# Rescheduling the per-image front end: paired stage-1 matmul groups, the basis product moved to GpSimd, and a reordered VectorE and TensorE software pipeline

A Trainium2 kernel in raw Bass, reviewed for correctness before it was run.

## The reference

~~~python
import numpy as np
import jax
import jax.numpy as jnp
def _softmax(x, axis=-1):
    return jax.nn.softmax(x, axis=axis)
def _gelu(x):
    return jax.nn.gelu(x, approximate=True)
def _silu(x):
    return jax.nn.silu(x)
def _sigmoid(x):
    return jax.nn.sigmoid(x)
def _layernorm(x, axis=-1, eps=1e-05):
    m = jnp.mean(x, axis=axis, keepdims=True)
    v = jnp.var(x, axis=axis, keepdims=True)
    return (x - m) / jnp.sqrt(v + eps)
def _scatter_add(tgt, idx, src, axis=0):
    return tgt.at[idx].add(src)
def _segment_sum(src, seg, n):
    return jax.ops.segment_sum(src, seg, n)
kernel_name = 'mk_conv_seq_d2_conv_nchw64_r2_2a6a9c'
def setup_inputs(seed: int=0):
    np.random.seed(seed)
    _w = jnp.asarray
    def _rec_inputs():
        import jax
        import jax.numpy as jnp
        _gk = jax.random.key(seed)
        x = -0.000125 + 0.9999 * jax.random.normal(jax.random.fold_in(_gk, 1), (8, 32, 128, 128), jnp.float32)
        return x
    x = _rec_inputs()
    def _L0_conv_setup():
        import jax, jax.numpy as jnp
        import numpy as np
        K = 3
        D = 1
        G = 8
        BN_EPS = 1e-05
        key = jax.random.key(seed)
        ks = jax.random.split(key, 8)
        N, C, H, W = (8, 32, 128, 128)
        k2 = K * K
        x = jax.random.normal(ks[0], (N, C, H, W), jnp.float32)
        conv_w = jax.random.normal(ks[1], (G * k2, C), jnp.float32) * (2.0 / C) ** 0.5
        bn_gamma = jnp.ones((G * k2,), jnp.float32)
        bn_beta = jnp.zeros((G * k2,), jnp.float32)
        bn_mean = jax.random.normal(ks[2], (G * k2,), jnp.float32) * 0.01
        bn_var = jax.random.uniform(ks[3], (G * k2,), jnp.float32, 0.5, 1.5)
        lamb_l = jax.random.normal(ks[4], (C,), jnp.float32) * 0.1
        lamb_h = jax.random.normal(ks[5], (C,), jnp.float32) * 0.1
        inside_all = jax.random.normal(ks[6], (C, 1, 1), jnp.float32) * 0.1
        return {'x': x, 'conv_w': conv_w, 'bn_gamma': bn_gamma, 'bn_beta': bn_beta, 'bn_mean': bn_mean, 'bn_var': bn_var, 'lamb_l': lamb_l, 'lamb_h': lamb_h, 'inside_all': inside_all}
    _L0_conv_all = _L0_conv_setup()
    _L0_conv_in = {k: v for k, v in _L0_conv_all.items() if k in ('conv_w', 'bn_gamma', 'bn_beta', 'bn_mean', 'bn_var', 'lamb_l', 'lamb_h', 'inside_all')}
    del _L0_conv_all
    def _L1_conv_setup():
        import jax, jax.numpy as jnp
        import numpy as np
        from jax import lax
        CUTOFF = 0.25
        SIGMA = 1.0
        RADIUS = 4
        def _gauss_kernel(sigma=SIGMA, radius=RADIUS):
            x = np.arange(-radius, radius + 1, dtype=np.float32)
            k = np.exp(-0.5 * (x / sigma) ** 2)
            return jnp.asarray(k / k.sum())
        def _blur_axis(x, axis, kernel):
            r = (kernel.shape[0] - 1) // 2
            pad = [(0, 0)] * x.ndim
            pad[axis] = (r, r)
            xp = jnp.pad(x, pad, mode='edge')
            out = jnp.zeros_like(x)
            for i in range(kernel.shape[0]):
                out = out + kernel[i] * lax.slice_in_dim(xp, i, i + x.shape[axis], axis=axis)
            return out
        def gaussian_smoothing_4d(x):
            k = _gauss_kernel().astype(x.dtype)
            for ax in range(4):
                x = _blur_axis(x, ax, k)
            return x
        def dht_2d(x):
            return (jnp.fft.fftn(x, axes=(2, 3)).real - jnp.fft.fftn(jnp.flip(x, axis=(2, 3)), axes=(2, 3)).imag).astype(x.dtype)
        def _neg_k(a):
            return jnp.roll(jnp.flip(a, axis=(-2, -1)), shift=(1, 1), axis=(-2, -1))
        def compl_mul2d(x1, x2):
            x1n, x2n = (_neg_k(x1), _neg_k(x2))
            e = lambda a, b: jnp.einsum('bixy,ioxy->boxy', a, b)
            return 0.5 * (e(x1, x2) - e(x1n, x2n) + e(x1, x2n) + e(x1n, x2))
        key = jax.random.key(seed)
        k1, k2 = jax.random.split(key)
        B, Cin, Cout, H, W, M1, M2 = (16, 32, 32, 64, 64, 20, 20)
        x = jax.random.normal(k1, (B, Cin, H, W), dtype=jnp.float32)
        scale = 1.0 / (Cin * Cout)
        w1 = scale * jax.random.uniform(k2, (Cin, Cout, M1, M2), dtype=jnp.float32)
        return {'x': x, 'w1': w1}
    _L1_conv_all = _L1_conv_setup()
    _L1_conv_in = {k: v for k, v in _L1_conv_all.items() if k in ('w1',)}
    del _L1_conv_all
    return {'x': x, 'L0_conv_conv_w': _L0_conv_in['conv_w'], 'L0_conv_bn_gamma': _L0_conv_in['bn_gamma'], 'L0_conv_bn_beta': _L0_conv_in['bn_beta'], 'L0_conv_bn_mean': _L0_conv_in['bn_mean'], 'L0_conv_bn_var': _L0_conv_in['bn_var'], 'L0_conv_lamb_l': _L0_conv_in['lamb_l'], 'L0_conv_lamb_h': _L0_conv_in['lamb_h'], 'L0_conv_inside_all': _L0_conv_in['inside_all'], 'L1_conv_w1': _L1_conv_in['w1']}
def reference(x, L0_conv_conv_w, L0_conv_bn_gamma, L0_conv_bn_beta, L0_conv_bn_mean, L0_conv_bn_var, L0_conv_lamb_l, L0_conv_lamb_h, L0_conv_inside_all, L1_conv_w1):
    import jax
    import jax.numpy as jnp
    def _L0_conv_ref(x, conv_w, bn_gamma, bn_beta, bn_mean, bn_var, lamb_l, lamb_h, inside_all):
        import jax, jax.numpy as jnp
        import numpy as np
        K = 3
        D = 1
        G = 8
        BN_EPS = 1e-05
        N, C, H, W = x.shape
        k2 = K * K
        pooled = x.mean(axis=(2, 3))
        lf = pooled @ conv_w.T
        lf = (lf - bn_mean) * (bn_gamma / jnp.sqrt(bn_var + BN_EPS)) + bn_beta
        lf = jnp.tanh(lf).reshape(N, G, 1, k2, 1)
        p = D * (K - 1) // 2
        xp = jnp.pad(x, ((0, 0), (0, 0), (p, p), (p, p)), mode='reflect')
        patches = jnp.stack([xp[:, :, i * D:i * D + H, j * D:j * D + W] for i in range(K) for j in range(K)], axis=2)
        xu = patches.reshape(N, G, C // G, k2, H * W)
        low_part = jnp.sum(xu * lf, axis=3).reshape(N, C, H, W)
        gap = x.mean(axis=(2, 3), keepdims=True)
        out_low = (low_part * (inside_all + 1.0) - inside_all * gap) * lamb_l[None, :, None, None]
        out_high = x * (lamb_h[None, :, None, None] + 1.0)
        return out_low + out_high
    def _L1_conv_ref(x, w1):
        import jax, jax.numpy as jnp
        import numpy as np
        from jax import lax
        CUTOFF = 0.25
        SIGMA = 1.0
        RADIUS = 4
        def _gauss_kernel(sigma=SIGMA, radius=RADIUS):
            x = np.arange(-radius, radius + 1, dtype=np.float32)
            k = np.exp(-0.5 * (x / sigma) ** 2)
            return jnp.asarray(k / k.sum())
        def _blur_axis(x, axis, kernel):
            r = (kernel.shape[0] - 1) // 2
            pad = [(0, 0)] * x.ndim
            pad[axis] = (r, r)
            xp = jnp.pad(x, pad, mode='edge')
            out = jnp.zeros_like(x)
            for i in range(kernel.shape[0]):
                out = out + kernel[i] * lax.slice_in_dim(xp, i, i + x.shape[axis], axis=axis)
            return out
        def gaussian_smoothing_4d(x):
            k = _gauss_kernel().astype(x.dtype)
            for ax in range(4):
                x = _blur_axis(x, ax, k)
            return x
        def dht_2d(x):
            return (jnp.fft.fftn(x, axes=(2, 3)).real - jnp.fft.fftn(jnp.flip(x, axis=(2, 3)), axes=(2, 3)).imag).astype(x.dtype)
        def _neg_k(a):
            return jnp.roll(jnp.flip(a, axis=(-2, -1)), shift=(1, 1), axis=(-2, -1))
        def compl_mul2d(x1, x2):
            x1n, x2n = (_neg_k(x1), _neg_k(x2))
            e = lambda a, b: jnp.einsum('bixy,ioxy->boxy', a, b)
            return 0.5 * (e(x1, x2) - e(x1n, x2n) + e(x1, x2n) + e(x1n, x2))
        B, _, H, W = x.shape
        Cout, M1, M2 = (w1.shape[1], w1.shape[2], w1.shape[3])
        x_ht = dht_2d(x)
        out_ht = jnp.zeros((B, Cout, H, W), dtype=x.dtype)
        out_ht = out_ht.at[:, :, :M1, :M2].set(compl_mul2d(x_ht[:, :, :M1, :M2], w1))
        y = dht_2d(out_ht) / (H * W)
        y = gaussian_smoothing_4d(y)
        freqs = jnp.fft.fftfreq(W)
        mask = (jnp.abs(freqs) <= CUTOFF).astype(y.dtype)
        return y * mask
    def _gn(v, G=32, eps=1e-05):
        B_, C_, H_, W_ = v.shape
        g = v.reshape(B_, G, C_ // G, H_, W_)
        m = jnp.mean(g, axis=(2, 3, 4), keepdims=True)
        s = jnp.var(g, axis=(2, 3, 4), keepdims=True)
        return ((g - m) / jnp.sqrt(s + eps)).reshape(v.shape)
    def _ln_c(v, eps=1e-06):
        m = jnp.mean(v, axis=1, keepdims=True)
        s = jnp.var(v, axis=1, keepdims=True)
        return (v - m) / jnp.sqrt(s + eps)
    def _ln_t(v, eps=1e-05):
        m = jnp.mean(v, axis=-1, keepdims=True)
        s = jnp.var(v, axis=-1, keepdims=True)
        return (v - m) / jnp.sqrt(s + eps)
    def _to_tokens(v):
        B_, C_, H_, W_ = v.shape
        return v.reshape(B_, C_, H_ * W_).transpose(0, 2, 1)
    def _from_tokens(t, like):
        B_, C_, H_, W_ = like.shape
        return t.transpose(0, 2, 1).reshape(B_, C_, H_, W_)
    x = _L0_conv_ref(x, L0_conv_conv_w, L0_conv_bn_gamma, L0_conv_bn_beta, L0_conv_bn_mean, L0_conv_bn_var, L0_conv_lamb_l, L0_conv_lamb_h, L0_conv_inside_all)
    x = _L1_conv_ref(x, L1_conv_w1)
    return x
_drawn_inputs = setup_inputs
def setup_inputs(seed=0):
    import zlib
    import numpy as np
    out = dict(_drawn_inputs(seed))
    spreads = {'L0_conv_bn_gamma': (1.0, 0.6), 'L0_conv_bn_beta': (0.0, 0.443)}
    factors = {'L0_conv_conv_w': 73.255,
     'L0_conv_bn_mean': 138.973,
     'L0_conv_bn_var': 200.0,
     'L0_conv_inside_all': 8.0}
    for name, (base, spread) in spreads.items():
        noise = np.random.default_rng([zlib.crc32(name.encode()), seed]).standard_normal(out[name].shape)
        drawn = base * np.exp(spread * noise) if base else spread * noise
        out[name] = jnp.asarray(drawn.astype(out[name].dtype))
    for name, factor in factors.items():
        out[name] = (out[name] * factor).astype(out[name].dtype)
    return out
~~~

## The kernel before

This version passed the check below.

Parts that the change does not touch are left out, as marked.

~~~python
from contextlib import ExitStack
import numpy as np
import concourse.bass as bass
from concourse import mybir
N, C, H = 8, 32, 128
MODES = 20
GROUPS, TAPS = 8, 9
J, Q, S = 4, 3, 2
SQ = S * Q
IDX = SQ + 2
FN = 32
YC = 2 * FN
KT = TAPS + 1
KROWS = GROUPS * TAPS + 2
KPAD = 80
PLANE = SQ * MODES
NB1 = MODES + 1
WIDE = SQ * NB1
ND, NA, NB = 2 * WIDE, 3 * SQ * 8, 4 * WIDE
NTAB = ND + NA + NB
NTERM = 9
NROW = NB
TROWS = 32 + KT
HALF = 33
NW = 2 * HALF
NF = MODES + 1
TRIPLES = 12
BPAD = 32
REACH = 4
LOWER = 12
EARLY = 2
SUMMED = 5
FRONT = EARLY + 1
LATE = N - EARLY + 2
O_LT = 0
O_RU = 2 * YC
O_BAS = O_RU + 4 * FN
O_BT = O_BAS + 384
O_TW = O_BT + N * N
O_LH = O_TW + NW
O_TURN = O_LH + 3 * H
NC128 = O_TURN + S * Q * C + 14
P_A, P_B = 0, C
P_ONE = 2 * C
P_GAMMA, P_BETA, P_MEAN, P_VAR = (P_ONE + 1 + i for i in range(4))
P_PICK = P_VAR + 1
NPAR = P_PICK + 64
# ... lines 48 to 64 left out
def constants():
# ... lines 66 to 145 left out
    for s in range(S):
        for q in range(Q):
            at = O_TURN + (s * Q + (q if s == 0 else Q - 1 - q)) * C
            wide[q * C:(q + 1) * C, at:at + C] = blur_matrix(C).T[:, order]
    table = np.zeros((2, KT, J, NROW), np.float32)
    table[0, :, :, :ND + NA], table[1] = taps[:, :, :ND + NA], taps[:, :, ND + NA:]
    return wide, table.reshape(2, KT, -1)
def hartley_conv_kernel(nc, x, wide, taps_table, params, conv_wt, mix_w, out):
    fp32 = mybir.dt.float32
    ALU = mybir.AluOpType
    ACT = mybir.ActivationFunctionType
    AX = mybir.AxisListType
    UNITS = 2
    HC = C // 2
    G1 = 8
    NG1 = C // G1
    def view(ap, *dims):
        return bass.AP(tensor=ap.tensor, offset=ap.offset, ap=[ap.ap[0], *[list(d) for d in dims]])
# ... lines 164 to 166 left out
    with ctx:
        def sb(name, shape):
            return ctx.enter_context(nc.sbuf_tensor(name, shape, fp32))
        def sem(name):
            return ctx.enter_context(nc.semaphore(name))
        x_ring = sb("x_ring", [128, 2, C // 2, 2, H])
        k_wide = sb("k_wide", [128, NC128])
        table = sb("table", [TROWS, J * NROW])
        par = sb("par", [KPAD, NPAR])
# ... lines 176 to 183 left out
        kb = sb("kb", [64, 2, C])
        prod_a = sb("prod_a", [128, 3 * SQ, 8])
        coef_a = sb("coef_a", [128, 3 * SQ])
        terms = sb("terms", [128, NTERM, WIDE])
        parts = sb("parts", [128, 2, 2, Q * MODES])
        spread = sb("spread", [128, N, PLANE])
        acc = sb("acc", [128, N, PLANE])
        idle = sb("idle", [128, 256])
# ... lines 192 to 197 left out
        ps = ctx.enter_context(nc.psum_tensor("ps", [128, 8, 512], fp32))
        consts_in, params_in, table_in, rest_in = map(
            sem, ("consts_in", "params_in", "table_in", "rest_in"))
        weights_in = sem("weights_in")
        x_in = [sem(f"x_in{i}") for i in range(2 * NG1)]
        idle_ready, basis_in = sem("idle_ready"), sem("basis_in")
        s1_done, y_ready, s2_done, data_out = map(sem, ("s1_done", "y_ready", "s2_done", "data_out"))
        setup, root_done, gains_done, lf_done, tanh_done, scaled, picked, kb_done = map(
            sem, ("setup", "root_done", "gains_done", "lf_done", "tanh_done", "scaled", "picked", "kb_done"))
        coef_done, coef_used, f_step, parts_done, spread_done, acc_done, last_share = map(
            sem, ("coef_done", "coef_used", "f_step", "parts_done", "spread_done", "acc_done", "last_share"))
        zeroed, mixin_dve, mixin_act, mixin_pool, mix_done, mixed_act, mixed_dve, fixed = map(
            sem, ("zeroed", "mixin_dve", "mixin_act", "mixin_pool", "mix_done", "mixed_act", "mixed_dve", "fixed"))
        gaps_zero, turned, modes_act, modes_dve, t_done, cols_act, cols_dve = map(
            sem, ("gaps_zero", "turned", "modes_act", "modes_dve", "t_done", "cols_act", "cols_dve"))
        f_done, rows_act, rows_dve = map(sem, ("f_done", "rows_act", "rows_dve"))
        out_done = [sem(f"out_done{i}") for i in range(2)]
        B_DATA, B_LF, B_COEF = 4, 5, 6
        B_T, B_F = 3, (5, 6, 7)
        B_IDLE = 3
        B_TURN, B_MIX_A, B_MIX_B = 1, 0, (0, 7, 0)
        F_LINKS = 7
        WPART = S * Q * MODES // 8
        def const(offset, *dims):
            return view(k_wide[:, offset:offset + 1], *dims)
        block = ctx.enter_context(nc.Block())
        CHUNKS = [(s, r, 6 if s == 0 else 5) for s in range(3) for r in range(2)]
        PLACED = (1, 1, 2, 2, 3, 3)
        ROUND = 3
        SHARE = blur_matrix(N)
        def row_bank(n, k):
            return B_F[k % 2] if n < EARLY else B_F[k % 3]
        def row_bank_before(n, k):
            for back in range(n * 6 + k - 1, -1, -1):
                if row_bank(back // 6, back % 6) == row_bank(n, k):
                    return back // 6, back % 6
        def modes_kept_act(n):
            return 2 * (n + 1) if n < EARLY else EARLY + n + 1
        def modes_kept_dve(n):
            return max(n + 1 - EARLY, 0)
# ... lines 238 to 241 left out
        def mixed_slot(n):
            return n if n < EARLY else n + 1
        def raw_slot(m):
            return EARLY if m == SUMMED else FRONT + LATE - N + m
        def shares(n):
            return [m for m in range(SUMMED, N) if SHARE[n, m]]
        def fixes(n):
            return sum(len(shares(k)) for k in range(n + 1))
        @block.sync
        def _(sp):
            row_pairs = x.rearrange("n (k g) h w -> n k (g h w)", g=2).rearrange("n k (q e) -> n q k e", e=2 * H)
            def load(n, g):
                u = n % 2
                if n >= 2:
                    sp.wait_ge(s1_done, (n - 2) * NG1 + g + 1)
                cut = slice(g * G1 // 2, (g + 1) * G1 // 2)
                sp.dma_start(x_ring[:, u, cut, :, :].rearrange("q k r w -> q k (r w)"), row_pairs[n, :, cut, :]
                             ).then_inc(x_in[u * NG1 + g], 16)
            def load_table(part):
                sp.dma_start(table[32 * part:32 * part + KT, :], taps_table[part]).then_inc(table_in, 16)
            def load_weights(piece):
                cut = slice(piece * WPART, (piece + 1) * WPART)
                sp.dma_start(w_sb[:, cut, :], mix_w[:, cut, :]).then_inc(weights_in, 16)
            sp.dma_start(k_wide[:, 0:O_BAS], wide[:, 0:O_BAS]).then_inc(consts_in, 16)
            for g in range(NG1):
                load(0, g)
            sp.dma_start(par[:, :], params).then_inc(params_in, 16)
            sp.dma_start(conv_sb[:, :], conv_wt).then_inc(params_in, 16)
            for part in range(2):
                load_table(part)
            for g in range(NG1):
                load(1, g)
            sp.dma_start(k_wide[:, O_BAS:O_TW], wide[:, O_BAS:O_TW]).then_inc(basis_in, 16)
            for n in range(2, N):
                for g in range(NG1):
                    load(n, g)
                    if n in (3, 4):
                        load_weights((n - 3) * NG1 + g)
                if n == 5:
                    sp.dma_start(k_wide[:, O_TW:], wide[:, O_TW:]).then_inc(rest_in, 16)
            by_pair = out.rearrange("n (k g) h w -> n k (g h w)", g=2).rearrange("n k (q e) -> n q k e", e=2 * H)
            for n in range(N):
                for s in range(3):
                    sp.wait_ge(rows_act, n * ROUND + PLACED[2 * s])
                    sp.wait_ge(rows_dve, n * ROUND + PLACED[2 * s])
                    sp.dma_start(by_pair[n, :, s:HC:3, :],
                                 rows[:, n % 2, s:HC:3, :, :].rearrange("q k r w -> q k (r w)")
                                 ).then_inc(out_done[n % 2], 16)
            for u in range(2):
                sp.wait_ge(out_done[u], 48 * (N // 2))
        @block.tensor
        def _(pe):
            def keep_busy(count, bank=0):
                for _ in range(count):
                    nc.tensor.matmul(ps[:, bank, 0:256], idle[:, 0:128], idle[:, :], start=True, stop=True)
            def stage1(n, g):
                u = n % 2
                pe.wait_ge(x_in[u * NG1 + g], n // 2 * 16 + 16)
                if n and g % 2 == 0:
                    pe.wait_ge(y_ready, (n - 1) * UNITS + g // 2 + 1)
                size = G1 // 2 * 64
                for r in range(2):
                    for side in range(2):
                        for odd in range(2):
                            half = slice(odd * 64, odd * 64 + 64)
                            last = nc.tensor.matmul(
                                ps[side * 64:side * 64 + 64, g // 2 * 2 + odd, g % 2 * size:(g % 2 + 1) * size],
                                k_wide[half, O_LT + r * YC:O_LT + (r + 1) * YC],
                                view(x_ring[half, u, g * G1 // 2, r, side * 64:side * 64 + 1], (2 * H, G1 // 2), (1, 64)),
                                start=(r == 0), stop=(r == 1))
                last.then_inc(s1_done, 1)
            def stage2(n):
                pe.wait_ge(y_ready, (n + 1) * UNITS)
                if n:
                    pe.wait_ge(data_out, n)
                for part in range(2):
                    for side in range(2):
                        for j in range(J):
                            last = nc.tensor.matmul(
                                ps[32 * j:32 * j + 32, B_DATA, part * C * IDX:(part + 1) * C * IDX],
                                const(O_RU + (part * 2 + side) * FN, (1, FN)),
                                view(y_sb[:, n % 2, 0, side, j * IDX:j * IDX + 1], (YC, C), (1, IDX)),
                                start=(side == 0), stop=(side == 1))
                last.then_inc(s2_done, 1)
            def filter_logits(n):
                if n == 0:
                    pe.wait_ge(params_in, 32)
                else:
                    pe.wait_ge(kb_done, n)
                pe.wait_ge(data_out, n + 1)
                nc.tensor.matmul(ps[0:GROUPS * TAPS, B_LF, 0:1], conv_sb[:, :], data[0:C, n % 2, 0, 0, 0:1],
                                 start=True, stop=True).then_inc(lf_done, 1)
            def pick_taps(n):
                pe.wait_ge(scaled, n + 1)
                nc.tensor.matmul(ps[0:64, B_LF, C:2 * C], par[0:KROWS, P_PICK:P_PICK + 64], tap_scaled[0:KROWS, n % 2, :],
                                 start=True, stop=True).then_inc(picked, 1)
            def coefficients(n):
                if n == 0:
                    pe.wait_ge(table_in, 32)
                else:
                    pe.wait_ge(coef_used, n)
                pe.wait_ge(kb_done, n + 1)
                for j in range(J):
                    for part, size in ((0, ND + NA), (1, NB)):
                        rows_in = slice(32 * part, 32 * part + KT)
                        last = nc.tensor.matmul(ps[32 * j:32 * j + 32, B_COEF + part, 0:size],
                                                kb[rows_in, n % 2, :], table[rows_in, j * NROW:j * NROW + size],
                                                start=True, stop=True)
                last.then_inc(coef_done, 1)
            pe.wait_ge(idle_ready, 1)
            keep_busy(3)
            pe.wait_ge(consts_in, 16)
            for g in range(NG1):
                stage1(0, g)
            for n in range(1, N):
                stage1(n, 0)
                if n >= 2:
                    coefficients(n - 2)
                stage1(n, 1)
                stage2(n - 1)
                stage1(n, 2)
                filter_logits(n - 1)
                stage1(n, 3)
                pick_taps(n - 1)
            def mix(mixin, count, place, bs):
                for b in bs:
                    bank, at = place(b)
                    for q in range(Q):
                        for s in range(S):
                            last = nc.tensor.matmul(
                                view(ps[q * C:(q + 1) * C, bank, at:at + 1], (1, 2 * J * count)),
                                w_sb[:, (s * Q + q) * MODES + b, :],
                                mixin[:, q * MODES + b, :, 1 - s:3 - s, :], start=(s == 0), stop=(s == 1))
                return last
            def mix_early(bs):
                return mix(mixin_a, FRONT, lambda b: (B_MIX_A, b * 2 * J * FRONT), bs)
# ... lines 378 to 385 left out
            coefficients(N - 2)
            stage2(N - 1)
            pe.wait_ge(weights_in, 8 * 16)
            pe.wait_ge(mixin_act, 1)
            pe.wait_ge(mixin_pool, 1)
            mix_early(range(8))
            filter_logits(N - 1)
            mix_early(range(8, MODES)).then_inc(mix_done, 1)
            pick_taps(N - 1)
            keep_busy(1, B_IDLE)
            coefficients(N - 1)
            pe.wait_ge(rest_in, 16)
            def turn(n):
                pe.wait_ge(mixed_act, 1)
                if n:
                    pe.wait_ge(fixed, fixes(n))
                if n == 0:
                    pe.wait_ge(gaps_zero, 1)
                else:
                    pe.wait_ge(modes_act, modes_kept_act(n - 1))
                    pe.wait_ge(modes_dve, modes_kept_dve(n - 1))
                for s in range(S):
                    for j in range(J):
                        here = [q for q in range(Q) if (Q * j + q <= MODES // 2 if s == 0
                                                        else 0 < Q * j + q < MODES // 2)]
                        a = Q * j + here[0] if s == 0 else MODES - (Q * j + here[-1])
                        first = here[0] if s == 0 else Q - 1 - here[-1]
                        size = len(here) * C
                        for quad in range(4):
                            to = a + quad % 2
                            bank, slot = (0, to) if to < LOWER else (1, to - LOWER)
                            last = nc.tensor.matmul(
                                ps[32 * quad:32 * quad + 32, B_TURN + bank, slot * C:slot * C + size],
                                mixed[:, mixed_slot(n), s * J + j, :],
                                k_wide[0:Q * C, O_TURN + (s * Q + first) * C:O_TURN + (s * Q + first) * C + size],
                                start=True, stop=True)
                last.then_inc(turned, 1)
            def to_columns(n):
                u = n % 2
# ... lines 425 to 429 left out
                for t in range(TRIPLES):
# ... lines 431 to 435 left out
                    if t in (5, TRIPLES - 1):
                        last.then_inc(t_done, 1)
            def to_rows(n, part):
                u = n % 2
# ... lines 440 to 442 left out
                for k in range(3 * part, 3 * part + 3):
                    s, r, nt = CHUNKS[k]
                    before = row_bank_before(n, k)
                    if before:
                        pe.wait_ge(rows_act if before[1] % 2 == 0 else rows_dve, before[0] * ROUND + PLACED[before[1]])
                    for g in range(2):
                        last = nc.tensor.matmul(ps[64 * g:64 * g + 64, row_bank(n, k), 0:nt * NW],
                                                const(O_LH + s * H + r * H // 2, (1, H // 2)),
                                                cols[:, u, 6 * g:6 * g + nt, :], start=True, stop=True)
                    last.then_inc(f_done, 1)
            turn(0)
            keep_busy(2, B_IDLE)
            to_columns(0)
            turn(1)
            pe.wait_ge(coef_used, N)
            to_rows(0, 0)
            to_columns(1)
# ... lines 460 to 474 left out
        def place_modes(copy, bank, u):
            lo, size = (0, LOWER) if bank == 0 else (LOWER, NF - LOWER)
            return copy(view(modes[:, u, lo:lo + 1], (NF, C), (1, size)),
                        view(ps[:, B_TURN + bank, 0:1], (1, C), (C, size)))
        def place_rows(copy, n, k):
            s, r, nt = CHUNKS[k]
            return copy(view(rows[:, n % 2, s, r, 0:1], (3 * 2 * H, nt), (H - HALF, 2), (1, HALF)),
                        view(ps[:, row_bank(n, k), 0:1], (NW, nt), (HALF, 2), (1, HALF)))
        def unmix(copy, bank, b0, nb, first, count):
            row, step = S * J * BPAD, 2 * J * count
            copy(view(mixed[:, first, 0, b0:b0 + 1], (BPAD, J), (row, count), (1, nb)),
                 view(ps[0:Q * C, bank, 0:1], (2 * count, J), (1, count), (step, nb)))
            skip = 0
            if b0 == 0:
                skip = 1
                copy(view(mixed[:, first, J, 0:1], (BPAD, J), (row, count)),
                     view(ps[0:Q * C, bank, count:count + 1], (2 * count, J), (1, count)))
            top, at = MODES - b0 - skip, count + skip * step
            return copy(view(mixed[:, first, J, top:top + 1], (BPAD, J), (row, count), (-1, nb - skip)),
                        view(ps[0:Q * C, bank, at:at + 1], (2 * count, J), (1, count), (step, nb - skip)))
        def place_parts(copy, mixin, j, n0, count, source, step):
            part = slice(C * j, C * j + C)
            size = mixin.shape[-1]
            return copy(view(mixin[part, 0, j, 0, n0:n0 + 1], (size, 2), (J * 3 * size, Q * MODES), (1, count)),
                        view(source[part], (Q * MODES, 2), (1, Q * MODES), (step, count)))
        def place_minus(negate, mixin, j, n0, count, source, step):
            part = slice(C * j, C * j + C)
            size = mixin.shape[-1]
            return negate(view(mixin[part, 0, j, 2, n0:n0 + 1], (J * 3 * size, Q * MODES), (1, count)),
                          view(source[part], (1, Q * MODES), (step, count)))
        @block.scalar
        def _(act):
            def taps(n):
                act.wait_ge(lf_done, n + 1)
                if n == 0:
                    act.wait_ge(gains_done, 2)
                nc.scalar.activation(tap_tanh[0:GROUPS * TAPS, n % 2:n % 2 + 1], ps[0:GROUPS * TAPS, B_LF, 0:1],
                                     ACT.Tanh, bias=bn[0:GROUPS * TAPS, 4:5], scale=bn[0:GROUPS * TAPS, 3:4]
                                     ).then_inc(tanh_done, 1)
                act.wait_ge(tanh_done, n + 1)
# ... lines 515 to 517 left out
                if n >= 2:
                    act.wait_ge(coef_done, n - 1)
                nc.scalar.copy(kb[:, n % 2, :], ps[0:64, B_LF, C:2 * C]).then_inc(kb_done, 1)
            act.wait_ge(setup, 2)
            nc.scalar.activation(bn[:, 1:2], bn[:, 0:1], ACT.Sqrt).then_inc(root_done, 1)
            def negate(out, in_):
                return nc.scalar.mul(out, in_, -1.0)
            for n in range(N - 1):
                taps(n)
            act.wait_ge(acc_done, SUMMED)
            act.wait_ge(zeroed, 1)
            for j in range(J):
                place_minus(negate, mixin_a, j, 0, EARLY, acc[:, 0, 0:1], PLANE)
            act.wait_ge(parts_done, SUMMED + 1)
            for j in range(J):
                last = place_minus(negate, mixin_a, j, EARLY, 1, parts[:, SUMMED % 2, 0, 0:1], 0)
            last.then_inc(mixin_act, 1)
            for j in range(J):
                last = place_minus(negate, mixin_b, j, 0, N - EARLY, acc[:, EARLY, 0:1], PLANE)
            last.then_inc(mixin_act, 1)
            taps(N - 1)
            act.wait_ge(zeroed, 2)
# ... lines 540 to 548 left out
            def cols_step(n):
                act.wait_ge(t_done, n * 2 + 1)
                nc.scalar.copy(cols[:, n % 2, 0:6, :], ps[:, B_T, 0:6 * NW]).then_inc(cols_act, 1)
                if n == 0:
                    act.wait_ge(t_done, n * 2 + 2)
                    nc.scalar.copy(cols[:, n % 2, 6:TRIPLES, :], ps[:, B_T + 1, 0:(TRIPLES - 6) * NW]).then_inc(cols_act, 1)
            def rows_step(n, chunks):
                if n >= 2:
# ... lines 557 to 584 left out
        def _(dve):
            tt, tr = nc.vector.tensor_tensor, nc.vector.tensor_reduce
            nc.vector.memset(idle[:, :], 0.5).then_inc(idle_ready, 1)
            def prepare():
                col = lambda at: par[:, at:at + 1]
                nc.vector.memset(tap_tanh[:, :], 1.0).then_inc(setup, 1)
                dve.wait_ge(params_in, 32)
                nc.vector.tensor_scalar(bn[:, 0:1], col(P_VAR), 1e-5, None, ALU.add).then_inc(setup, 1)
                nc.vector.scalar_tensor_tensor(tap_gain[:, :], par[:, P_A:P_A + C], col(P_ONE), par[:, P_B:P_B + C],
                                               op0=ALU.add, op1=ALU.mult).then_inc(gains_done, 1)
                dve.wait_ge(root_done, 1)
                nc.vector.reciprocal(bn[:, 2:3], bn[:, 1:2]).then_inc(setup, 1)
                dve.wait_ge(setup, 3)
                tt(bn[:, 0:1], col(P_GAMMA), bn[:, 2:3], ALU.mult).then_inc(setup, 1)
                dve.wait_ge(setup, 4)
                tt(bn[:, 1:2], col(P_MEAN), bn[:, 0:1], ALU.mult).then_inc(setup, 1)
                nc.vector.tensor_scalar(bn[:, 3:4], bn[:, 0:1], 1.0 / (H * H), None, ALU.mult)
                dve.wait_ge(setup, 5)
                tt(bn[:, 4:5], col(P_BETA), bn[:, 1:2], ALU.subtract).then_inc(gains_done, 1)
            def turn_y(n, unit):
                dve.wait_ge(s1_done, n * NG1 + 2 * unit + 2)
                if n >= 2 and unit == 0:
                    dve.wait_ge(s2_done, n - 1)
                half = C // 2
                nc.vector.transpose(
                    view(y_sb[:, n % 2, unit * half, 0, 0:1], (1, half * YC)),
                    view(ps[:, 2 * unit, 0:1], (1, half * YC))).then_inc(y_ready, 1)
            def turn_data(n):
                dve.wait_ge(s2_done, n + 1)
                if n >= 2:
                    dve.wait_ge(lf_done, n - 1)
                nc.vector.transpose(
                    view(data[:, n % 2, 0, 0, 0:1], (FN, 2), (2 * FN, IDX), (1, FN)),
                    view(ps[:, B_DATA, 0:1], (C * IDX, 2), (1, IDX), (IDX, C))).then_inc(data_out, 1)
            def combine_products(m):
                entry = lambda i, part, f, *dims: view(data[:, m % 2, i, part, f:f + 1], *dims)
                low = lambda at, *dims: view(ps[:, B_COEF, at:at + 1], *dims)
                dve.wait_ge(coef_done, m + 1)
                dve.wait_ge(data_out, m + 1)
                tt(view(prod_a[:, 0, 0:1], (8 * SQ, 3), (8, SQ), (1, 4)), entry(0, 0, NB1, (0, 3), (2 * FN, SQ), (1, 4)),
                   low(ND, (8 * SQ, 3), (8, SQ), (1, 4)), ALU.mult)
                tt(view(prod_a[:, 0, 4:5], (8, 3 * SQ), (2, 2), (1, 2)),
                   entry(SQ, 0, NB1, (0, 3 * SQ), (2 * FN, 2), (1, 2)),
                   low(ND + 4, (8, 3 * SQ), (2, 2), (1, 2)), ALU.mult).then_inc(f_step, 1)
                if m:
                    dve.wait_ge(parts_done, m)
                tt(view(terms[:, 0, 0:1], (NB1, SQ), (WIDE, 2), (1, NB1)),
                   entry(0, 0, 0, (2 * FN, SQ), (FN, 2), (1, NB1)),
                   low(0, (NB1, SQ), (WIDE, 2), (1, NB1)), ALU.mult)
                tt(view(terms[:, 2, 0:1], (WIDE, 4), (NB1, SQ), (1, NB1)),
                   entry(SQ, 0, 0, (FN, 4), (0, SQ), (1, NB1)),
                   view(ps[:, B_COEF + 1, 0:1], (WIDE, 4), (NB1, SQ), (1, NB1)), ALU.mult).then_inc(coef_used, 1)
            def combine_edges(m):
                base = m * F_LINKS
                dve.wait_ge(f_step, base + 1)
                tr(coef_a[:, :], prod_a[:, :, :], AX.X, ALU.add).then_inc(f_step, 1)
                dve.wait_ge(f_step, base + 2)
                tt(view(terms[:, 6, 0:1], (NB1, 3 * SQ), (1, NB1)), view(coef_a[:, 0:1], (1, 3 * SQ), (0, NB1)),
                   const(O_BAS, (NB1, 3 * SQ), (1, NB1)), ALU.mult).then_inc(f_step, 1)
            def combine_sum(m):
                base = m * F_LINKS
                flat = lambda plane, count: view(terms[:, plane, 0:1], (1, count * WIDE))
                dve.wait_ge(coef_used, m + 1)
                dve.wait_ge(f_step, base + 3)
                tt(flat(0, 4), flat(0, 4), flat(4, 4), ALU.add).then_inc(f_step, 1)
                dve.wait_ge(f_step, base + 4)
                tt(flat(0, 2), flat(0, 2), flat(2, 2), ALU.add).then_inc(f_step, 1)
                dve.wait_ge(f_step, base + 5)
                tt(flat(0, 1), flat(0, 1), flat(1, 1), ALU.add).then_inc(f_step, 1)
                dve.wait_ge(f_step, base + 6)
                tt(flat(0, 1), flat(0, 1), flat(8, 1), ALU.add).then_inc(f_step, 1)
                dve.wait_ge(f_step, base + 7)
                if 2 <= m < SUMMED + 2:
                    dve.wait_ge(acc_done, m - 1)
                elif m >= SUMMED + 2:
                    dve.wait_ge(mixin_pool, 1)
                    dve.wait_ge(mixin_act, 1)
                low = view(terms[:, 0, 0:1], (NB1, Q), (1, MODES))
                high = view(terms[:, 0, Q * NB1 + MODES:Q * NB1 + MODES + 1], (NB1, Q), (-1, MODES))
                for part, op in ((0, ALU.subtract), (1, ALU.add)):
                    last = tt(view(parts[:, m % 2, part, 0:1], (MODES, Q), (1, MODES)), low, high, op)
                last.then_inc(parts_done, 1)
            def fix(n):
                for i, m in enumerate(shares(n)):
                    if i:
                        dve.wait_ge(fixed, fixes(n - 1) + i)
                    nc.vector.scalar_tensor_tensor(
                        mixed[:, mixed_slot(n), :, :], mixed[:, raw_slot(m), :, :], float(SHARE[n, m]),
                        mixed[:, mixed_slot(n), :, :], op0=ALU.mult, op1=ALU.add).then_inc(fixed, 1)
            turn_y(0, 0)
            turn_y(0, 1)
            prepare()
            for n in range(1, N):
                if n >= 2:
                    combine_products(n - 2)
                turn_y(n, 0)
                turn_data(n - 1)
                if n == 2:
                    dve.wait_ge(basis_in, 16)
                if n >= 2:
                    combine_edges(n - 2)
                    combine_sum(n - 2)
                turn_y(n, 1)
            combine_products(N - 2)
            turn_data(N - 1)
            for quad in range(4):
                bank, slot = (1, NF - 1 - LOWER) if quad % 2 == 0 else (0, 0)
                last = nc.vector.memset(ps[32 * quad:32 * quad + 32, B_TURN + bank, slot * C:slot * C + C], 0.0)
            last.then_inc(gaps_zero, 1)
            combine_edges(N - 2)
            combine_sum(N - 2)
            dve.wait_ge(mixed_act, 1)
# ... lines 697 to 699 left out
            combine_sum(N - 1)
            dve.wait_ge(parts_done, N)
            dve.wait_ge(zeroed, 1)
            def negate(out, in_):
                return nc.vector.tensor_scalar(out, in_, -1.0, None, ALU.mult)
            for j in range(J):
                last = place_parts(nc.vector.tensor_copy, mixin_b, j, LATE - 1, 1, parts[:, (N - 1) % 2, 0, 0:1], 0)
                if j % 2 == 0:
                    last = place_minus(negate, mixin_b, j, LATE - 1, 1, parts[:, (N - 1) % 2, 0, 0:1], 0)
            last.then_inc(mixin_dve, 1)
            def modes_step(n):
                if n < EARLY:
# ... lines 712 to 715 left out
            def cols_step(n):
                dve.wait_ge(t_done, n * 2 + 2)
                nc.vector.tensor_copy(cols[:, n % 2, 6:TRIPLES, :],
                                      ps[:, B_T + 1, 0:(TRIPLES - 6) * NW]).then_inc(cols_dve, 1)
            def rows_step(n, chunks):
                if n >= 2:
# ... lines 722 to 749 left out
        @block.gpsimd
        def _(pool):
            tt = nc.gpsimd.tensor_tensor
            nc.gpsimd.memset(mixin_a[:, :, :, :, :], 0.0)
            nc.gpsimd.memset(mixin_b[:, :, :, :, :], 0.0).then_inc(zeroed, 1)
            nc.gpsimd.memset(mixed[:, :, :, :], 0.0).then_inc(zeroed, 1)
            nc.gpsimd.memset(modes[:, :, :], 0.0)
            nc.gpsimd.memset(rows[:, :, :, :, :], 0.0).then_inc(zeroed, 1)
            pool.wait_ge(basis_in, 16)
            def spread_step(n):
                pool.wait_ge(parts_done, n + 1)
                src = view(parts[:, n % 2, 0, 0:1], (0, N), (1, PLANE))
                at = O_BT + n * N
                weight = view(k_wide[:, at:at + 1], (1, N), (0, PLANE))
                if n == 0:
                    tt(acc[:, :, :], src, weight, ALU.mult).then_inc(acc_done, 1)
                    return
                pool.wait_ge(acc_done, n)
                tt(spread[:, :, :], src, weight, ALU.mult).then_inc(spread_done, 1)
                pool.wait_ge(spread_done, n)
                tt(acc[:, :, :], acc[:, :, :], spread[:, :, :], ALU.add).then_inc(acc_done, 1)
            def negate(out, in_):
                return nc.gpsimd.tensor_scalar(out, in_, -1.0, None, ALU.mult)
            for n in range(SUMMED):
                spread_step(n)
            pool.wait_ge(acc_done, SUMMED)
            pool.wait_ge(zeroed, 1)
            for j in range(J):
                place_parts(nc.gpsimd.tensor_copy, mixin_a, j, 0, EARLY, acc[:, 0, 0:1], PLANE)
            pool.wait_ge(parts_done, SUMMED + 1)
            for j in range(J):
                last = place_parts(nc.gpsimd.tensor_copy, mixin_a, j, EARLY, 1, parts[:, SUMMED % 2, 0, 0:1], 0)
            last.then_inc(mixin_pool, 1)
            for j in range(J):
                place_parts(nc.gpsimd.tensor_copy, mixin_b, j, 0, N - EARLY, acc[:, EARLY, 0:1], PLANE)
            pool.wait_ge(parts_done, N - 1)
            for j in range(J):
                place_parts(nc.gpsimd.tensor_copy, mixin_b, j, LATE - 2, 1, parts[:, N % 2, 0, 0:1], 0)
                place_minus(negate, mixin_b, j, LATE - 2, 1, parts[:, N % 2, 0, 0:1], 0)
            pool.wait_ge(parts_done, N)
            for j in (1, 3):
                last = place_minus(negate, mixin_b, j, LATE - 1, 1, parts[:, (N - 1) % 2, 0, 0:1], 0)
            last.then_inc(mixin_pool, 1)
def kernel(**inputs):
    import concourse.bacc as bacc
    from concourse.bass_utils import run_bass_kernel_spmd
    wide, table = constants()
    w1 = np.asarray(inputs["L1_conv_w1"])
    a_at = np.array([[[frequency(s, j, q) for q in range(Q)] for s in range(S)] for j in range(J)])
# ... lines 799 to 806 left out
    for g in range(GROUPS):
        at, own = slice(g * TAPS, (g + 1) * TAPS), slice(g * C // GROUPS, (g + 1) * C // GROUPS)
        params[at, P_A:P_A + C][:, own] = given["inside_all"][own]
        params[at, P_B:P_B + C][:, own] = given["lamb_l"][own]
    params[KROWS - 2, P_A:P_A + C], params[KROWS - 2, P_B:P_B + C] = given["inside_all"], given["lamb_l"]
    params[KROWS - 1, P_A:P_A + C], params[KROWS - 1, P_B:P_B + C] = given["lamb_h"], 1
# ... lines 813 to 818 left out
    params[:, P_VAR] = 1
    for at, k in ((P_GAMMA, "bn_gamma"), (P_BETA, "bn_beta"), (P_MEAN, "bn_mean"), (P_VAR, "bn_var")):
        params[0:GROUPS * TAPS, at] = given[k]
    arrays = {
        "x": np.ascontiguousarray(inputs["x"]),
        "wide": wide,
        "taps_table": table,
        "params": params,
# ... lines 827 to 830 left out
    args = [nc.dram_tensor(k, a.shape, mybir.dt.from_np(a.dtype), kind="ExternalInput").ap()
            for k, a in arrays.items()]
    out = nc.dram_tensor("out", (N, C, H, H), mybir.dt.float32, kind="ExternalOutput").ap()
# ... lines 834 to 837 left out
~~~

## The change

The change shortens the per-image loop of the first phase. From image 2 on, stage-1 matmuls are issued two channel groups at a time, so each fills a whole PSUM bank (the last unit of image 7 stays split), and `s1_done` now counts units instead of groups. The basis product of `combine_edges` moves from VectorE to GpSimd for the first `SUMMED` images, signalled through `basis_done`, and GpSimd splits its accumulation into `spread_step` and `acc_step` so that the pieces interleave. TensorE and VectorE are reordered around this, and the mixing weights and late constants are loaded after all of `x`.

~~~diff
--- before.py
+++ after.py
@@ -203,10 +203,10 @@
         idle_ready, basis_in = sem("idle_ready"), sem("basis_in")
         s1_done, y_ready, s2_done, data_out = map(sem, ("s1_done", "y_ready", "s2_done", "data_out"))
         setup, root_done, gains_done, lf_done, tanh_done, scaled, picked, kb_done = map(
             sem, ("setup", "root_done", "gains_done", "lf_done", "tanh_done", "scaled", "picked", "kb_done"))
-        coef_done, coef_used, f_step, parts_done, spread_done, acc_done, last_share = map(
-            sem, ("coef_done", "coef_used", "f_step", "parts_done", "spread_done", "acc_done", "last_share"))
+        coef_done, coef_used, f_step, parts_done, spread_done, acc_done, basis_done = map(
+            sem, ("coef_done", "coef_used", "f_step", "parts_done", "spread_done", "acc_done", "basis_done"))
         zeroed, mixin_dve, mixin_act, mixin_pool, mix_done, mixed_act, mixed_dve, fixed = map(
             sem, ("zeroed", "mixin_dve", "mixin_act", "mixin_pool", "mix_done", "mixed_act", "mixed_dve", "fixed"))
         gaps_zero, turned, modes_act, modes_dve, t_done, cols_act, cols_dve = map(
             sem, ("gaps_zero", "turned", "modes_act", "modes_dve", "t_done", "cols_act", "cols_dve"))
@@ -215,9 +215,9 @@
         B_DATA, B_LF, B_COEF = 4, 5, 6
         B_T, B_F = 3, (5, 6, 7)
         B_IDLE = 3
         B_TURN, B_MIX_A, B_MIX_B = 1, 0, (0, 7, 0)
-        F_LINKS = 7
+        F_LINKS = 6
         WPART = S * Q * MODES // 8
         def const(offset, *dims):
             return view(k_wide[:, offset:offset + 1], *dims)
         block = ctx.enter_context(nc.Block())
@@ -252,9 +252,9 @@
             row_pairs = x.rearrange("n (k g) h w -> n k (g h w)", g=2).rearrange("n k (q e) -> n q k e", e=2 * H)
             def load(n, g):
                 u = n % 2
                 if n >= 2:
-                    sp.wait_ge(s1_done, (n - 2) * NG1 + g + 1)
+                    sp.wait_ge(s1_done, (n - 2) * UNITS + g // 2 + 1)
                 cut = slice(g * G1 // 2, (g + 1) * G1 // 2)
                 sp.dma_start(x_ring[:, u, cut, :, :].rearrange("q k r w -> q k (r w)"), row_pairs[n, :, cut, :]
                              ).then_inc(x_in[u * NG1 + g], 16)
             def load_table(part):
@@ -274,12 +274,11 @@
             sp.dma_start(k_wide[:, O_BAS:O_TW], wide[:, O_BAS:O_TW]).then_inc(basis_in, 16)
             for n in range(2, N):
                 for g in range(NG1):
                     load(n, g)
-                    if n in (3, 4):
-                        load_weights((n - 3) * NG1 + g)
-                if n == 5:
-                    sp.dma_start(k_wide[:, O_TW:], wide[:, O_TW:]).then_inc(rest_in, 16)
+            for piece in range(8):
+                load_weights(piece)
+            sp.dma_start(k_wide[:, O_TW:], wide[:, O_TW:]).then_inc(rest_in, 16)
             by_pair = out.rearrange("n (k g) h w -> n k (g h w)", g=2).rearrange("n k (q e) -> n q k e", e=2 * H)
             for n in range(N):
                 for s in range(3):
                     sp.wait_ge(rows_act, n * ROUND + PLACED[2 * s])
@@ -293,24 +292,33 @@
         def _(pe):
             def keep_busy(count, bank=0):
                 for _ in range(count):
                     nc.tensor.matmul(ps[:, bank, 0:256], idle[:, 0:128], idle[:, :], start=True, stop=True)
-            def stage1(n, g):
+            def stage1(n, g0, count):
                 u = n % 2
-                pe.wait_ge(x_in[u * NG1 + g], n // 2 * 16 + 16)
-                if n and g % 2 == 0:
-                    pe.wait_ge(y_ready, (n - 1) * UNITS + g // 2 + 1)
-                size = G1 // 2 * 64
+                for g in range(g0, g0 + count):
+                    pe.wait_ge(x_in[u * NG1 + g], n // 2 * 16 + 16)
+                if n and g0 % 2 == 0:
+                    pe.wait_ge(y_ready, (n - 1) * UNITS + g0 // 2 + 1)
+                nk = count * G1 // 2
+                at = g0 % 2 * (G1 // 2) * 64
                 for r in range(2):
                     for side in range(2):
                         for odd in range(2):
                             half = slice(odd * 64, odd * 64 + 64)
                             last = nc.tensor.matmul(
-                                ps[side * 64:side * 64 + 64, g // 2 * 2 + odd, g % 2 * size:(g % 2 + 1) * size],
+                                ps[side * 64:side * 64 + 64, g0 // 2 * 2 + odd, at:at + nk * 64],
                                 k_wide[half, O_LT + r * YC:O_LT + (r + 1) * YC],
-                                view(x_ring[half, u, g * G1 // 2, r, side * 64:side * 64 + 1], (2 * H, G1 // 2), (1, 64)),
+                                view(x_ring[half, u, g0 * G1 // 2, r, side * 64:side * 64 + 1], (2 * H, nk), (1, 64)),
                                 start=(r == 0), stop=(r == 1))
-                last.then_inc(s1_done, 1)
+                if (g0 + count) % 2 == 0:
+                    last.then_inc(s1_done, 1)
+            def stage1_half(n, unit):
+                if n < 2:
+                    stage1(n, 2 * unit, 1)
+                    stage1(n, 2 * unit + 1, 1)
+                else:
+                    stage1(n, 2 * unit, 2)
             def stage2(n):
                 pe.wait_ge(y_ready, (n + 1) * UNITS)
                 if n:
                     pe.wait_ge(data_out, n)
@@ -350,20 +358,24 @@
                 last.then_inc(coef_done, 1)
             pe.wait_ge(idle_ready, 1)
             keep_busy(3)
             pe.wait_ge(consts_in, 16)
-            for g in range(NG1):
-                stage1(0, g)
+            stage1_half(0, 0)
+            stage1_half(0, 1)
             for n in range(1, N):
-                stage1(n, 0)
+                stage1_half(n, 0)
+                if n >= 2:
+                    pick_taps(n - 2)
+                stage2(n - 1)
                 if n >= 2:
                     coefficients(n - 2)
-                stage1(n, 1)
-                stage2(n - 1)
-                stage1(n, 2)
-                filter_logits(n - 1)
-                stage1(n, 3)
-                pick_taps(n - 1)
+                if n < N - 1:
+                    stage1_half(n, 1)
+                    filter_logits(n - 1)
+            stage1(N - 1, 2, 1)
+            filter_logits(N - 2)
+            stage1(N - 1, 3, 1)
+            pick_taps(N - 2)
             def mix(mixin, count, place, bs):
                 for b in bs:
                     bank, at = place(b)
                     for q in range(Q):
@@ -501,8 +513,11 @@
             part = slice(C * j, C * j + C)
             size = mixin.shape[-1]
             return negate(view(mixin[part, 0, j, 2, n0:n0 + 1], (J * 3 * size, Q * MODES), (1, count)),
                           view(source[part], (1, Q * MODES), (step, count)))
+        def basis_product(tt, m):
+            return tt(view(terms[:, 6, 0:1], (NB1, 3 * SQ), (1, NB1)), view(coef_a[:, 0:1], (1, 3 * SQ), (0, NB1)),
+                      const(O_BAS, (NB1, 3 * SQ), (1, NB1)), mybir.AluOpType.mult)
         @block.scalar
         def _(act):
             def taps(n):
                 act.wait_ge(lf_done, n + 1)
@@ -601,9 +616,9 @@
                 nc.vector.tensor_scalar(bn[:, 3:4], bn[:, 0:1], 1.0 / (H * H), None, ALU.mult)
                 dve.wait_ge(setup, 5)
                 tt(bn[:, 4:5], col(P_BETA), bn[:, 1:2], ALU.subtract).then_inc(gains_done, 1)
             def turn_y(n, unit):
-                dve.wait_ge(s1_done, n * NG1 + 2 * unit + 2)
+                dve.wait_ge(s1_done, n * UNITS + unit + 1)
                 if n >= 2 and unit == 0:
                     dve.wait_ge(s2_done, n - 1)
                 half = C // 2
                 nc.vector.transpose(
@@ -637,24 +652,25 @@
             def combine_edges(m):
                 base = m * F_LINKS
                 dve.wait_ge(f_step, base + 1)
                 tr(coef_a[:, :], prod_a[:, :, :], AX.X, ALU.add).then_inc(f_step, 1)
-                dve.wait_ge(f_step, base + 2)
-                tt(view(terms[:, 6, 0:1], (NB1, 3 * SQ), (1, NB1)), view(coef_a[:, 0:1], (1, 3 * SQ), (0, NB1)),
-                   const(O_BAS, (NB1, 3 * SQ), (1, NB1)), ALU.mult).then_inc(f_step, 1)
+                if m >= SUMMED:
+                    dve.wait_ge(f_step, base + 2)
+                    basis_product(tt, m).then_inc(basis_done, 1)
             def combine_sum(m):
                 base = m * F_LINKS
                 flat = lambda plane, count: view(terms[:, plane, 0:1], (1, count * WIDE))
                 dve.wait_ge(coef_used, m + 1)
+                dve.wait_ge(f_step, base + 2)
+                dve.wait_ge(basis_done, m + 1)
+                tt(flat(0, 4), flat(0, 4), flat(4, 4), ALU.add).then_inc(f_step, 1)
                 dve.wait_ge(f_step, base + 3)
-                tt(flat(0, 4), flat(0, 4), flat(4, 4), ALU.add).then_inc(f_step, 1)
+                tt(flat(0, 2), flat(0, 2), flat(2, 2), ALU.add).then_inc(f_step, 1)
                 dve.wait_ge(f_step, base + 4)
-                tt(flat(0, 2), flat(0, 2), flat(2, 2), ALU.add).then_inc(f_step, 1)
+                tt(flat(0, 1), flat(0, 1), flat(1, 1), ALU.add).then_inc(f_step, 1)
                 dve.wait_ge(f_step, base + 5)
-                tt(flat(0, 1), flat(0, 1), flat(1, 1), ALU.add).then_inc(f_step, 1)
+                tt(flat(0, 1), flat(0, 1), flat(8, 1), ALU.add).then_inc(f_step, 1)
                 dve.wait_ge(f_step, base + 6)
-                tt(flat(0, 1), flat(0, 1), flat(8, 1), ALU.add).then_inc(f_step, 1)
-                dve.wait_ge(f_step, base + 7)
                 if 2 <= m < SUMMED + 2:
                     dve.wait_ge(acc_done, m - 1)
                 elif m >= SUMMED + 2:
                     dve.wait_ge(mixin_pool, 1)
@@ -674,18 +690,16 @@
             turn_y(0, 0)
             turn_y(0, 1)
             prepare()
             for n in range(1, N):
-                if n >= 2:
-                    combine_products(n - 2)
                 turn_y(n, 0)
                 turn_data(n - 1)
-                if n == 2:
-                    dve.wait_ge(basis_in, 16)
-                if n >= 2:
+                if n >= 2:
+                    combine_products(n - 2)
                     combine_edges(n - 2)
+                turn_y(n, 1)
+                if 2 <= n < N - 1:
                     combine_sum(n - 2)
-                turn_y(n, 1)
             combine_products(N - 2)
             turn_data(N - 1)
             for quad in range(4):
                 bank, slot = (1, NF - 1 - LOWER) if quad % 2 == 0 else (0, 0)
@@ -755,24 +769,36 @@
             nc.gpsimd.memset(mixed[:, :, :, :], 0.0).then_inc(zeroed, 1)
             nc.gpsimd.memset(modes[:, :, :], 0.0)
             nc.gpsimd.memset(rows[:, :, :, :, :], 0.0).then_inc(zeroed, 1)
             pool.wait_ge(basis_in, 16)
+            def scale_basis(n):
+                pool.wait_ge(f_step, n * F_LINKS + 2)
+                if n:
+                    pool.wait_ge(parts_done, n)
+                basis_product(tt, n).then_inc(basis_done, 1)
             def spread_step(n):
                 pool.wait_ge(parts_done, n + 1)
                 src = view(parts[:, n % 2, 0, 0:1], (0, N), (1, PLANE))
                 at = O_BT + n * N
                 weight = view(k_wide[:, at:at + 1], (1, N), (0, PLANE))
                 if n == 0:
                     tt(acc[:, :, :], src, weight, ALU.mult).then_inc(acc_done, 1)
                     return
+                tt(spread[:, :, :], src, weight, ALU.mult).then_inc(spread_done, 1)
+            def acc_step(n):
+                pool.wait_ge(spread_done, n)
                 pool.wait_ge(acc_done, n)
-                tt(spread[:, :, :], src, weight, ALU.mult).then_inc(spread_done, 1)
-                pool.wait_ge(spread_done, n)
                 tt(acc[:, :, :], acc[:, :, :], spread[:, :, :], ALU.add).then_inc(acc_done, 1)
             def negate(out, in_):
                 return nc.gpsimd.tensor_scalar(out, in_, -1.0, None, ALU.mult)
-            for n in range(SUMMED):
+            scale_basis(0)
+            spread_step(0)
+            for n in range(1, SUMMED):
+                scale_basis(n)
+                if n >= 2:
+                    acc_step(n - 1)
                 spread_step(n)
+            acc_step(SUMMED - 1)
             pool.wait_ge(acc_done, SUMMED)
             pool.wait_ge(zeroed, 1)
             for j in range(J):
                 place_parts(nc.gpsimd.tensor_copy, mixin_a, j, 0, EARLY, acc[:, 0, 0:1], PLANE)
~~~

## The check

The check is the build for the chip, then a run in the instruction-level simulator with its race detector on. The run must end, and the outputs must be finite and agree with the reference within bounds. The ways it can end:

A. it passes
B. a data race: two accesses to the same memory (SBUF, PSUM or DRAM) that nothing orders, a PSUM bank conflict among them
C. a semaphore race: a wait that different increments can meet, or an increment or clear that is not ordered with a wait and can change what the wait sees
D. deadlock or hang: instructions wait on each other for ever, whether the build finds the cycle, the simulator stops, or the run times out
E. NaN or inf turns up in an output or on the way
F. wrong values: finite, but they differ from the reference by more than the check allows
G. a read of memory that was never written or still holds another tile's data, or an access out of bounds
H. the build refuses the kernel: no space, an operand or instruction that the hardware rules do not allow, or a check of the builder such as low-precision accumulation
I. the chip stops the program with an error

## The review, before the run

**Order of VectorE steps and `parts_done` (least trusted).** `combine_products(m)` keeps `if m: dve.wait_ge(parts_done, m)`. Only `combine_sum` increments `parts_done`, once per image, so `combine_sum(m-1)` must come earlier in VectorE's own stream.

The old loop ran `combine_sum(n - 2)` for n = 2..7, which is m = 0..5. The new guard is `if 2 <= n < N - 1:`. With N = 8 it admits n = 2..6, which is m = 0..4.

At n = 7 the loop runs `combine_products(5)`, `combine_edges(5)` and `turn_y(7, 1)`, and then ends. The next line is `combine_products(N - 2)`, that is m = 6, and it waits for `parts_done` >= 6. The count is 5.

The later calls, `combine_sum(N - 2)` and `combine_sum(N - 1)`, sit behind this wait on the same engine, and no other engine increments `parts_done`. VectorE therefore waits on itself for ever.

ScalarE then stalls at `act.wait_ge(parts_done, SUMMED + 1)`, which also needs 6, and GpSimd stalls at the same count before it places slot `EARLY`. TensorE stalls on `mixin_act`, and SP on `rows_act`.

The `f_step` arithmetic agrees. `F_LINKS` is 6, but image 5 supplies only two links (32). `combine_products(6)` would bring it to 33, while `combine_edges(6)` wants 37. Even without the first wait, the kernel would stop there.

**GpSimd `spread` reuse.** `spread_step(n)` no longer waits for `acc_done` before writing `spread`, which `acc_step(n-1)` has just read. `parts_done >= n+1` does not cover this, because `combine_sum(n)` waits only for `acc_done >= n-1`. Program order on one engine is all that remains. Both instructions are elementwise on the same partitions, so each core touches only its own 16, and this is write-after-read. If the detector demands a semaphore here, it would report a race at n = 2, before the stall.

**Checked and found safe.**
- `s1_done`: every unit increments once, for the single-group path (g0 odd), the double path and the split last image. `load` and `turn_y` were rescaled to `UNITS`.
- Stage 1: `nk = 8` gives 8·64 = 512 fp32 columns, exactly one bank. The column layout matches the former two halves, and r = 0 starts each accumulation.
- Banks 0–3: `y_ready` still guards each unit before it is overwritten.
- `f_step`: one from products, one from the reduce and four adds give 6 per image, as long as every stage runs.
- `basis_done`: GpSimd supplies 1..5 and VectorE the rest. VectorE increments for m = 5 only after `combine_sum(4)` waited for 5, so the two sources are ordered.
- `coef_a`: `tr` for image m follows the wait for `basis_done >= m` in `combine_sum(m-1)`, so GpSimd's read is finished.
- `terms` planes 6–8: GpSimd waits for `parts_done >= n`, after all adds of the previous image.
- Basis constants: VectorE lost its `basis_in` wait but inherits the order through `basis_done` from GpSimd, which waited for it.
- `parts`: for m = 3 to 6, slot m%2 is rewritten after `acc_done >= m-1`, which means `acc_step(m-2)` finished and so its spread did too; m = 2 waits for the product of `spread_step(0)`, and m = 7 for `mixin_pool` and `mixin_act`.
- `data`: `turn_data(n)` follows `combine_products(n-2)` by one iteration, with VectorE's own wait on `coef_used` or `f_step` between them, and `lf_done` covers TensorE.
- Bank 5 and `kb`: `pick_taps(n-2)` precedes `coefficients(n-2)`, and `filter_logits(n-1)` waits for `kb_done`. There is no cycle among TensorE, ScalarE and VectorE through n = 7.
- Weights: 8 pieces of 15 slices, one wait for the full 128. `rest_in` still reaches 16.
- Numerics are unchanged: the same fp32 products run on another engine. No new SBUF space is taken.

Chances: A 2%, B 12%, C 2%, D 80%, E 0.5%, F 1.5%, G 1%, H 0.5%, I 0.5%.

Forecast: D.

## The result

The version failed with a data race.

~~~text
RaceCondition: Single-core race (core 0)
WRITE(spread) without proper synchronization with prior op READ(spread) which is Pool instruction #16, but this WRITE is only synchronized with Pool instructions through #15.
Prior Instruction I-2205 :  PL TensorTensor wait:S[acc_done]>=1 out=[dt.float32@acc_set:[[960, 128], [1, 960]]] in=[dt.float32@acc_set:[[960, 128], [1, 960]], dt.float32@spread_set:[[960, 128], [1, 960]]] op=AluOpType.add  update:S[acc_done]++1
Current Instruction I-2207 :  PL TensorTensor wait:S[parts_done]>=3 out=[dt.float32@spread_set:[[960, 128], [1, 960]]] in=[dt.float32@parts_set:[[240, 128], [0, 8], [1, 120]], dt.float32@k_wide_set+656:[[1360, 128], [1, 8], [0, 120]]] op=AluOpType.mult  update:S[spread_done]++1
~~~

## The repair

A later version passed the same check. Against the failing version:

~~~diff
--- before.py
+++ after.py
@@ -693,18 +693,19 @@
             for n in range(1, N):
                 turn_y(n, 0)
                 turn_data(n - 1)
                 if n >= 2:
                     combine_products(n - 2)
                     combine_edges(n - 2)
                 turn_y(n, 1)
                 if 2 <= n < N - 1:
                     combine_sum(n - 2)
+            combine_sum(SUMMED)
             combine_products(N - 2)
             turn_data(N - 1)
             for quad in range(4):
                 bank, slot = (1, NF - 1 - LOWER) if quad % 2 == 0 else (0, 0)
                 last = nc.vector.memset(ps[32 * quad:32 * quad + 32, B_TURN + bank, slot * C:slot * C + C], 0.0)
             last.then_inc(gaps_zero, 1)
             combine_edges(N - 2)
             combine_sum(N - 2)
             dve.wait_ge(mixed_act, 1)
@@ -777,18 +778,20 @@
                 basis_product(tt, n).then_inc(basis_done, 1)
             def spread_step(n):
                 pool.wait_ge(parts_done, n + 1)
                 src = view(parts[:, n % 2, 0, 0:1], (0, N), (1, PLANE))
                 at = O_BT + n * N
                 weight = view(k_wide[:, at:at + 1], (1, N), (0, PLANE))
                 if n == 0:
                     tt(acc[:, :, :], src, weight, ALU.mult).then_inc(acc_done, 1)
                     return
+                if n >= 2:
+                    pool.wait_ge(acc_done, n)
                 tt(spread[:, :, :], src, weight, ALU.mult).then_inc(spread_done, 1)
             def acc_step(n):
                 pool.wait_ge(spread_done, n)
                 pool.wait_ge(acc_done, n)
                 tt(acc[:, :, :], acc[:, :, :], spread[:, :, :], ALU.add).then_inc(acc_done, 1)
             def negate(out, in_):
                 return nc.gpsimd.tensor_scalar(out, in_, -1.0, None, ALU.mult)
             scale_basis(0)
             spread_step(0)
~~~

## Which parts matter

Each of these was run through the same check:

- only the part of the repair at lines 702 to 702 (from `combine_products(N - 2)`) of the failing version: failed with a data race, as before
- only the part of the repair at lines 786 to 786 (from `tt(spread[:, :, :], src, weight, ALU.mult).then_inc(spread_done, 1)`) of the failing version: deadlocked ("DeadlockException: Deadlock detected! / simulate(): machine quiescent with 29 timeline(s) still parked — deadlock: /   core 0 I-124: parked on SemWait { wait: SyncWait { sync_type: semaphore, id: 150, ant_name: Some("rows_act"), wait_mode: sem_ge_imm, wait_value: Some(1), wait_reg: None }, receive_overhead_ns: 0 }")

## Why

**The fault.** In the old `spread_step(n)`, `pool.wait_ge(acc_done, n)` stood in front of the multiply that writes `spread`. The change moved that wait into `acc_step`, behind the multiply. `spread_step(n)` now waits only at `pool.wait_ge(parts_done, n + 1)` before it overwrites all of `spread`.

`acc_done` reaches 1 with the product of `spread_step(0)`, and `acc_step(k)` brings it to k + 1. For n >= 2 the old wait for `acc_done` >= n therefore proved that the add for image n - 1, the last reader of `spread`, had finished.

**The trip.** The wait values in the message fix it. The prior instruction is an add that waits for `acc_done>=1`, so it is `acc_step(1)`. The current one is a multiply that waits for `parts_done>=3`, so it is `spread_step(2)`. In GpSimd's order for n = 2 the code is `scale_basis(2)`, `acc_step(1)`, `spread_step(2)`.

**What the remaining wait covers.** `parts_done` >= 3 comes from `combine_sum(2)` on VectorE. That call waits for `basis_done` >= 3, the completion of `scale_basis(2)`, and for `acc_done` >= 1, the product of `spread_step(0)`. Neither covers `acc_step(1)`.

This fits "only synchronized with Pool instructions through #15" with the reader as #16: `scale_basis(2)` stands directly before `acc_step(1)`. How the tool arrives at the numbers 15 and 16 is not shown. By the same code, n = 3 and n = 4 lack the order too.

**The repair.** The lines `if n >= 2:` and `pool.wait_ge(acc_done, n)` before the multiply remove the race. They restore a real completion edge from the last reader to the next writer. For n = 1 no earlier reader of `spread` exists, so the condition loses nothing. The run with this part alone reported no race; it ended in a deadlock instead.

**A second fault.** `combine_sum(SUMMED)` has nothing to do with the race: the run with it alone failed with the race as before. It cures an independent hang.

The loop guard `if 2 <= n < N - 1:` admits n = 2 to 6, so `combine_sum` runs for images 0 to 4 and `parts_done` stands at 5. The next call in VectorE's order, `combine_products(N - 2)`, waits for `parts_done` >= 6. In the printed code only `combine_sum` increments that semaphore, and the remaining calls, `combine_sum(N - 2)` and `combine_sum(N - 1)`, come later on the same engine. The waiter precedes every possible holder, so VectorE waits for itself.

`f_step` would also be short. Image 5 supplies two links, to 32; `combine_products(6)` makes 33, and `combine_edges(6)` asks for 37. The inserted call supplies both the missing `parts_done` and the four missing links.

The deadlock report prints one parked wait, `rows_act` at 1. That is the value SP asks for at its first output, n = 0 and s = 0. It is a late victim; the report does not print the VectorE wait, so that link rests on the code.

**Why the race is first.** `spread_step(2)` needs `combine_sum(2)`, which VectorE issues in its trip n = 4. The hang comes only after trip n = 7.

**Not settled.** The runs do not separate the `n >= 2` condition from an unconditional wait (not run).

## On a chip

The page "GPSIMD Engine Reference" says each Q7 core serves its own 16 partitions and starts the next instruction once it has finished its share of the last; both instructions touch `spread` on the same partitions, so by that account this overwrite would probably do no harm. No chip run is shown. The missing `combine_sum` is another matter: by the code it would hang on a chip too.

## The review in hindsight

The review named both faults and chose the letter of the later one. It saw that `parts_done >= n+1` does not cover the reader of `spread`. It even wrote that the detector, if it demands a semaphore there, "would report a race at n = 2, before the stall". The outcome was exactly that.

The weight on the race was set by "Program order on one engine is all that remains. Both instructions are elementwise on the same partitions, so each core touches only its own 16". This is a sound argument about the engine, but it was used to weigh what a race detector accepts. Whether the detector takes program order for order was left open, and B got only 12%.

The code spoke against so low a weight. `combine_products` has `if m: dve.wait_ge(parts_done, m)` before VectorE overwrites `terms`, which VectorE itself read last, on a semaphore only VectorE increments. The old `spread_step` likewise waited for GpSimd's own `acc_done` before it wrote `spread`. A version that passed the check had waits on an engine's own semaphores before such reuse, and the diff took one away.

The hang analysis was right in its counts, and the run with only the `spread` part of the repair confirms that the kernel deadlocks. The order of the two failures was also right; the weight on the first was not.

## What to carry to other kernels

When a function is split so that its pieces interleave, list for each moved wait every hazard it covered. Here one `acc_done` wait guarded both the sum and the reuse of `spread`, and only the first kept its guard. In this run the race detector did not take program order on GpSimd as order between a read and a later overwrite, so for a single-slot buffer check that some completion wait covers its last reader even when reader and writer share an engine. When two faults are found, place them in time: the one that the check reports first decides how the run fails.
